# Layer-normalised cross-attention and mixture-of-experts layers with residuals, four batches

A Trainium2 kernel in raw Bass, and a series of changes to it. Each change is traced through the code, then its result is given.

The kernel runs four layers over `B = 4` batches of 512 rows, keeping the residual stream in `xs`: a cross-attention, an expert layer with a capacity, a second cross-attention and a grouped expert layer. Each engine has its own instruction stream, and all call the same `phases`, which does `first(b)` for every batch and then software-pipelines `step_a` to `step_d`, working on a new batch beside the previous one. `ln` is shared out: the vector engine computes statistics and `xn`, GpSimd the power for `rstd`, the tensor engine the transposes into `ps[0]`, and the scalar engine the copies to `lnT` and `lnTf`. The eight PSUM banks `ps[0]` to `ps[7]` and scratch such as `mv`, `xn`, `rec0` and `q1T` are reused across batches. Order between engines comes only from explicit semaphores, whose thresholds are linear in the batch index.

## The inputs

The reference program's inputs, by name, type and shape:

~~~text
x: float32 [4, 512, 128]
ctx_768: float32 [4, 154, 96]
L0_xattn_Wq: float32 [128, 128]
L0_xattn_bq: float32 [128]
L0_xattn_Wk: float32 [96, 128]
L0_xattn_bk: float32 [128]
L0_xattn_Wv: float32 [96, 128]
L0_xattn_bv: float32 [128]
L0_xattn_Wo: float32 [128, 128]
L0_xattn_bo: float32 [128]
L0_ffn_wg: float32 [128, 8]
L0_ffn_W: float32 [8, 128, 128]
L0_ffn_b: float32 [8, 128]
L1_xattn_Wq: float32 [128, 512]
L1_xattn_Wk: float32 [96, 512]
L1_xattn_Wv: float32 [96, 512]
L1_xattn_Wo: float32 [512, 128]
L1_xattn_bo: float32 [128]
L1_ffn_gate_w: float32 [16, 128]
L1_ffn_bias_e: float32 [16]
L1_ffn_up_w: float32 [16, 64, 128]
L1_ffn_down_w: float32 [16, 128, 64]
L1_ffn_shared_up: float32 [256, 128]
L1_ffn_shared_down: float32 [128, 256]
~~~

## The kernel

This version passes the check below. Parts that the changes do not touch are left out, as marked.

~~~python
from contextlib import ExitStack
import concourse.bass as bass
from concourse import mybir
ALU = mybir.AluOpType
ACT = mybir.ActivationFunctionType
AX = mybir.AxisListType.X
F32 = mybir.dt.float32
BF16 = mybir.dt.bfloat16
U32 = mybir.dt.uint32
P = 128
B = 4
NQ = 512
QT = NQ // P
NK = 154
DC = 96
D = 128
H0, HD0 = 16, 8
GH = 4
CH = 5
ROWS = GH * NK
PAIRS0 = H0 // 2
SCALE0 = HD0 ** -0.5
TERMS = [(0, 0), (0, 1), (0, 2), (1, 0), (1, 1), (2, 0)]
KR = len(TERMS) * 2 * HD0
KM = KR + 2
ODD = 52
PW = 3 * P
# ... lines 28 to 31 left out
FIRST = [128 * j // NK for j in range(CH)]
WIDE = [min(128 * j + 127, ROWS - 1) // NK - FIRST[j] + 1 for j in range(CH)]
E0 = 8
CAP = B * NQ // E0
E1 = 16
NG = 4
HT = 10
RT = 8
UPS = [[0, 1, 2], [3, 4, 5], [6, 7], [8, 9]]
PAD = -1.0e30
HIT = 1.0e30
EPS = 1e-5
def build(nc, x, ctx, wk0, bk0, wv0, bv0, wq0, bq0, wo0, bo0, wg, we, be,
          wq1, wk1, wv1, wo1, bo1, gate_w, bias_e, up_w, down_w, sup_w, sdown_w,
          cf, cb, kones, out):
    qd = nc.dram_tensor("q_parts", [3, P, B, NQ], BF16, kind="Internal").ap()
    kd = nc.dram_tensor("k_parts", [3, P, B, NK], BF16, kind="Internal").ap()
    es = ExitStack()
    with es:
        def sb(name, shape, dt=F32):
            return es.enter_context(nc.sbuf_tensor(name, shape, dt))
        cfs = sb("consts_f", [P, cf.shape[1]])
        cbs = sb("consts_b", [P, cb.shape[1]], BF16)
        ident = cfs[:, 0:P]
        headmask = cfs[:, P:P + CH * GH].rearrange("p (j a) -> p j a", a=GH)
        winmask = cfs[:, P + 20:P + 30].rearrange("p (j w) -> p j w", w=2)
        minus_half = cfs[:, P + 30:P + 34]
        identb = cbs[:, 0:P]
        before = cbs[:, P:2 * P]
        onesb = cbs[:, 2 * P:3 * P]
        sel8 = cbs[:, 3 * P:11 * P].rearrange("p (e c) -> p e c", c=P)
        sel48 = cbs[:, 11 * P:19 * P].rearrange("p (e c) -> p e c", c=P)
        pt0 = sb("pt0", [P, 4, NQ])
        ao0 = sb("ao0", [P, QT, D])
# ... lines 66 to 94 left out
        qp = sb("qp", [P, 3, NQ], BF16)
        big = sb("big", [P, B * PAIRS0 * NQ // 2])
        qst = big[0:KM, :].bitcast(BF16).rearrange("p (b r n) -> p b r n", b=B, r=PAIRS0)
        keys = sb("keys", [P, B * PAIRS0 * PW // 2])
        kst = keys[0:KM, :].bitcast(BF16).rearrange("p (b r c) -> p b r c", b=B, r=PAIRS0)
        v0 = sb("v0", [P, B, CH, 4, GH, HD0 + 1])
        k1 = sb("k1", [P, B, PAIRS1, 2, NK])
# ... lines 102 to 113 left out
        pt1 = work[:, 2 * G1 * CH * P:].rearrange("p (t c) -> p t c", t=2)
        rec1 = sb("rec1", [P, G1, GH])
        ao1 = big[:, 14 * NQ:15 * NQ]
        aoT1 = big[:, 15 * NQ:16 * NQ].rearrange("p (c n) -> p c n", n=P)
# ... lines 118 to 126 left out
        lex = sb("lex", [P, QT, E1])
        tick = sb("tick", [P, 2])
        col = sb("col", [P, QT])
        col2 = sb("col2", [P, QT])
# ... lines 131 to 150 left out
        ps = [es.enter_context(nc.psum_tensor(f"ps{n}", [P, 512], F32)) for n in range(8)]
        s = {n: es.enter_context(nc.semaphore(n)) for n in (
            "ld_ctx ld_x ld_cf ld_cb ld_b ld_w0 ld_w1 ld_nat ld_kones zeros padded ones_row kst_free "
            "ctxT_ps ctxT_in pads k0_ps k0_f k0_hi k0_r k0_mid k0_r2 k0_lo k_wr k_st c_pad k1_ps k1_lo k1_hi "
            "ctx4_in v_ps0 v_ps1 v0_in v1_in v_ones wt_ps wt_in "
            "q0_ps q0_f q0_hi q0_r q0_mid q0_r2 q0_lo q_wr q_st "
            "a_mp a_mx a_mT a_negm a_nm_st a_s a_exp a_pv a_rec a_nrm a_at a_ate a_op "
            "b_lg b_c b_sh b_ex b_mask b_pre b_loc b_keep b_kT b_kTb b_kTf b_bc b_mx b_mm b_bias "
            "c_q1 c_q1e c_qk c_mx c_sub c_tr c_exp c_pv c_rec c_nrm c_at c_ate c_op "
            "d_lg d_ex d_c d_c3 d_cTp d_cT d_up d_cb d_r d_g d_h d_dn out_wr "
            "xb0 xb2 r0 r1 r2 r3").split()}
        for k in range(4):
            for n in ("ln_st", "ln_ag", "ln_ve", "ln_rs", "ln_xn", "ln_xT", "ln_T"):
                s[f"{n}{k}"] = es.enter_context(nc.semaphore(f"{n}{k}"))
        s["ln_Tf1"] = es.enter_context(nc.semaphore("ln_Tf1"))
        s["ln_Tf3"] = es.enter_context(nc.semaphore("ln_Tf3"))
        def full(b, per, n, ring):
            return b * per + max(n + 1 - ring, 0)
        def phases(eng, first, step_a, step_b, step_c, step_d):
            first(0)
            with eng.Fori(1, B) as b:
                first(b)
            for step in (step_a, step_b, step_c, step_d):
                for i in range(QT):
                    step(0, None, i)
                for i in range(QT):
                    step(1, 0, i)
                with eng.Fori(2, B) as b:
                    for i in range(QT):
                        step(b, b - 1, i)
                for i in range(QT):
                    step(None, B - 1, i)
        RESID = {1: ("r0", 1), 2: ("r1", QT), 3: ("r2", QT)}
        block = es.enter_context(nc.Block())
        @block.sync
        def _(sp):
            sp.dma_start(ctxa, ctx.rearrange("b k c -> k b c")[0:P]).then_inc(s["ld_ctx"], 16)
            sp.dma_start(ctxb, ctx.rearrange("b k c -> k b c")[P:NK]).then_inc(s["ld_ctx"], 16)
            sp.dma_start(cfs[:], cf).then_inc(s["ld_cf"], 16)
            sp.dma_start(xs[:], x.rearrange("b (t p) d -> p (b t) d", p=P)).then_inc(s["ld_x"], 16)
# ... lines 191 to 199 left out
            sp.wait_ge(s["zeros"], 1)
            sp.wait_ge(s["k_wr"], 48)
            for t, (_, part) in enumerate(TERMS):
                for a in range(2):
                    for odd in range(2):
                        at = (t * 2 + a) * HD0
                        o = odd * ODD + a * NK
                        src = kd[part].rearrange("(r o a d) b k -> o a d b r k", o=2, a=2, d=HD0)[odd, a]
                        for b in range(B):
                            sp.dma_start(kst[at:at + HD0, b, odd:PAIRS0:2, o:o + NK],
                                         src[:, b]).then_inc(s["k_st"], 16)
            sp.dma_start(kst[KR:KM].rearrange("p b (r o) c -> p (b r) (o c)", o=2),
                         kones.unsqueeze(1).broadcast_to([2, B * PAIRS0 // 2, 2 * PW])).then_inc(s["ld_kones"], 16)
            def first(b):
                for n, have in enumerate(("q0_hi", "q0_mid", "q0_lo")):
                    sp.wait_ge(s[have], b + 1)
                    sp.dma_start(qd[n][:, b, :], qp[:, n, :]).then_inc(s["q_wr"], 16)
                sp.wait_ge(s["q_wr"], 48 * b + 48)
                for t, (part, _) in enumerate(TERMS):
                    sp.dma_start(qst[16 * t:16 * t + 16, b, :, :],
                                 qd[part].rearrange("(r q) b n -> q b r n", q=16)[:, b]).then_inc(s["q_st"], 16)
            def step_a(new, old, i):
                if new is not None and i == QT - 1:
                    sp.wait_ge(s["a_negm"], new + 1)
                    for a in range(2):
                        sp.dma_start(qst[KR + a:KR + a + 1, new, :, :],
                                     negm[a:H0:2, :]).then_inc(s["a_nm_st"], 16)
            def nothing(new, old, i):
                pass
            def step_d(new, old, i):
                if old is not None and i == QT - 1:
                    sp.wait_ge(s["r3"], old + 1)
                    sp.dma_start(out.rearrange("(b t p) d -> b p t d", b=B, p=P)[old],
                                 xs[:].rearrange("p (b t) d -> p b t d", b=B)[:, old]).then_inc(s["out_wr"], 16)
            phases(sp, first, step_a, nothing, nothing, step_d)
            sp.wait_ge(s["out_wr"], 16 * B)
        @block.gpsimd
        def _(pool):
# ... lines 238 to 240 left out
            def ln(k, b):
                pool.wait_ge(s[f"ln_ve{k}"], b + 1)
                nc.gpsimd.tensor_tensor(rstd[:, b, :], ve[:, b, :], minus_half, ALU.pow).then_inc(s[f"ln_rs{k}"], 1)
            def add_bias(k, b, bias, done):
                pool.wait_ge(s[f"ln_xn{k}"], QT * b + QT)
                xb = xs[:].rearrange("p (b t) d -> p b t d", b=B)[:, b]
                nc.gpsimd.tensor_tensor(xb, xb, bias[:].unsqueeze(1).broadcast_to([P, QT, D]), ALU.add)\
                    .then_inc(s[done], 1)
            pool.wait_ge(s["ld_b"], 48)
            def first(b):
                ln(0, b)
                pool.wait_ge(s["q0_hi"], b + 1)
                nc.gpsimd.tensor_tensor(qr, qf, qp[:, 0, :], ALU.subtract).then_inc(s["q0_r"], 1)
                pool.wait_ge(s["q0_mid"], b + 1)
                pool.wait_ge(s["q_wr"], 48 * b)
                nc.gpsimd.tensor_tensor(qp[:, 2, :], qr, qp[:, 1, :], ALU.subtract).then_inc(s["q0_lo"], 1)
                add_bias(0, b, bo0s, "xb0")
            def step_a(new, old, i):
                pass
            def step_b(new, old, i):
                if new is not None and i == 0:
                    ln(1, new)
            def step_c(new, old, i):
                if new is not None and i == 0:
                    ln(2, new)
                    add_bias(2, new, bo1s, "xb2")
            def step_d(new, old, i):
                if old is not None:
                    for j in ([0] if i == 0 else []) + ([i + 1] if i + 1 < QT else []):
                        for t in UPS[j]:
                            pool.wait_ge(s["d_r"], HT * old + t + 1)
                            pool.wait_ge(s["d_dn"], HT * old)
                            if t < RT:
                                pool.wait_ge(s["d_g"], RT * old + t + 1)
                            nc.gpsimd.tensor_tensor(hh[:, t, :], gg[:, t % 4, :] if t < RT else rr[:, t % 5, :],
                                                    rr[:, t % 5, :], ALU.mult).then_inc(s["d_h"], 1)
                if new is not None and i == 0:
                    ln(3, new)
            phases(pool, first, step_a, step_b, step_c, step_d)
        @block.scalar
        def _(act):
            for dst, src in ((wk0s[0:DC], wk0), (wk0s[DC:DC + 1], bk0.unsqueeze(0)), (wq0s[:], wq0),
                             (bq0s[:], bq0.unsqueeze(1)), (wv0s[0:DC], wv0), (wv0s[DC:DC + 1], bv0.unsqueeze(0)),
                             (wo0s[:], wo0)):
                act.dma_start(dst, src).then_inc(s["ld_w0"], 16)
            act.dma_start(cbs[:], cb).then_inc(s["ld_cb"], 16)
            for dst, src in ((wgs[:], wg), (bes[:], be), (nat_we, we.rearrange("e f h -> f e h")),
                             (nat_up, up_w.rearrange("(t u) i h -> (u i) t h", u=2)),
                             (nat_dn.rearrange("p t (u i) -> p t u i", u=2),
                              down_w.rearrange("(t u) d i -> d t u i", u=2)),
                             (nat_sup, sup_w.rearrange("(t p) h -> p t h", p=P)),
                             (nat_sdn, sdown_w.rearrange("d (t i) -> d t i", i=P)), (nat_gw, gate_w)):
                act.dma_start(dst, src).then_inc(s["ld_nat"], 16)
            for n in range(2):
                act.wait_ge(s["ctxT_ps"], n + 1)
                nc.scalar.activation(ctxT[0:DC, n * 2 * NK:(n + 1) * 2 * NK], ps[2 + n][0:DC, 0:2 * NK], ACT.Copy)\
                    .then_inc(s["ctxT_in"], 1)
            act.wait_ge(s["k0_f"], 2)
# ... lines 299 to 316 left out
            def lnT_out(k, b):
                act.wait_ge(s[f"ln_xT{k}"], b + 1)
                if k == 0:
                    act.wait_ge(s["q0_ps"], b)
                    nc.scalar.activation(lnTf[:], ps[0][:], ACT.Copy).then_inc(s["ln_T0"], 1)
                    return
                nc.scalar.activation(lnT[:, b, :], ps[0][:], ACT.Copy).then_inc(s[f"ln_T{k}"], 1)
                if k != 2:
                    act.wait_ge(s["b_lg" if k == 1 else "d_lg"], b)
                    nc.scalar.activation(lnTf[:], ps[0][:], ACT.Copy).then_inc(s[f"ln_Tf{k}"], 1)
            def first(b):
                lnT_out(0, b)
                act.wait_ge(s["q0_f"], b + 1)
                act.wait_ge(s["q_wr"], 48 * b)
                nc.scalar.activation(qp[:, 0, :], qf, ACT.Copy).then_inc(s["q0_hi"], 1)
                act.wait_ge(s["q0_r"], b + 1)
                nc.scalar.activation(qp[:, 1, :], qr, ACT.Copy).then_inc(s["q0_mid"], 1)
                act.wait_ge(s["v_ps1"], b + 1)
                for j in range(CH):
                    bank, at = ((6, 0), (6, 256), (7, 0), (7, 256), (6, 128))[j]
                    v = ps[bank][:, at:at + G1 * WIDE[j] * HD1].rearrange("p (g w d) -> p g w d", g=G1, w=WIDE[j])
                    for w in range(WIDE[j]):
                        nc.scalar.activation(v1[:, b, j, :, w, 0:HD1], v[:, :, w, :], ACT.Copy,
                                             scale=winmask[:, j, w:w + 1]).then_inc(s["v1_in"], 1)
            def step_a(new, old, i):
                if old is not None:
# ... lines 343 to 347 left out
                    if i == QT - 1:
                        act.wait_ge(s["a_at"], old + 1)
                        nc.scalar.activation(aoT0[:], ps[1][:], ACT.Copy).then_inc(s["a_ate"], 1)
                if new is not None and i == QT - 1:
                    act.wait_ge(s["a_mT"], new + 1)
                    act.wait_ge(s["a_nm_st"], 32 * new)
# ... lines 354 to 368 left out
            def step_c(new, old, i):
                def q1_out(b, i):
                    act.wait_ge(s["c_q1"], QT * b + i + 1)
                    act.wait_ge(s["c_qk"], 16 * b + 4 * i)
                    nc.scalar.activation(q1T.rearrange("p r n -> p (r n)"), ps[0][:], ACT.Copy).then_inc(s["c_q1e"], 1)
                def exps(b, i):
                    for u in range(3):
                        n = 3 * i + u
                        c = 512 if u < 2 else 256
                        act.wait_ge(s["c_tr"], 12 * b + n + 1)
                        act.wait_ge(s["c_pv"], full(b, 2 * QT, 2 * i + 1, 4))
                        nc.scalar.activation(pt1[:, i % 2, 512 * u:512 * u + c], ps[4 + n % 2][:, 0:c], ACT.Exp,
                                             scale=SCALE1).then_inc(s["c_exp"], 1)
                if old is not None:
# ... lines 383 to 390 left out
                    if i < QT - 2:
                        q1_out(old, i + 2)
                if new is not None and i == 0:
                    lnT_out(2, new)
            def step_d(new, old, i):
# ... lines 396 to 401 left out
                if new is not None:
# ... lines 403 to 408 left out
                    if i == 3:
                        act.wait_ge(s["d_cTp"], new + 1)
                        nc.scalar.activation(cT[:, new, :], ps[0][:, 0:256].bitcast(BF16), ACT.Copy)\
                            .then_inc(s["d_cT"], 1)
            phases(act, first, step_a, step_b, step_c, step_d)
        @block.tensor
        def _(pe):
# ... lines 416 to 454 left out
            pe.wait_ge(s["k1_hi"], 8)
            pe.wait_ge(s["ld_cb"], 16)
            def ln(k, b):
                for i in range(QT):
                    pe.wait_ge(s[f"ln_xn{k}"], QT * b + i + 1)
                    last = nc.tensor.transpose(ps[0][:, i * P:(i + 1) * P], xn[:, i, :], ident)
                last.then_inc(s[f"ln_xT{k}"], 1)
            def first(b):
                pe.wait_ge(s["ln_T0"], b)
                ln(0, b)
                pe.wait_ge(s["ln_T0"], b + 1)
                pe.wait_ge(s["q0_f"], b)
                mm(ps[1][:], wq0s[:], lnTf[:], start=True, stop=True).then_inc(s["q0_ps"], 1)
                pe.wait_ge(s["ctx4_in"], b + 1)
                pe.wait_ge(s["v0_in"], CH * b)
                for j in range(CH):
                    last = mm(ps[4 + j // 4][:, j % 4 * P:j % 4 * P + P], ctx4[:, j * P:(j + 1) * P], wv0s,
                              start=True, stop=True)
                last.then_inc(s["v_ps0"], 1)
                pe.wait_ge(s["v1_in"], 8 * b)
                for j in (0, 4, 1, 2, 3):
                    bank, at = ((6, 0), (6, 256), (7, 0), (7, 256), (6, 128))[j]
                    n = WIDE[j] * HD1
                    rhs = wv1s.rearrange("p (g c) -> p g c", g=G1)[:, :, FIRST[j] * HD1:FIRST[j] * HD1 + n]
                    last = mm(ps[bank][:, at:at + G1 * n].rearrange("p (g c) -> p g c", g=G1),
                              ctx4[0:DC, j * P:(j + 1) * P], rhs, start=True, stop=True)
                last.then_inc(s["v_ps1"], 1)
            PARTS = [[(0, 0)], [(0, P)], [(0, 2 * P), (1, 0)], [(1, P)], [(1, 2 * P)]]
            def step_a(new, old, i):
                def maxima(p):
                    n = PAIRS0 * i + p
                    o = p % 2 * ODD
                    pe.wait_ge(s["a_mx"], full(new, PAIRS0 * QT, n, 2))
                    mm(ps[2 + p % 2][:, 0:2 * NK], qst[0:KR, new, p, i * P:(i + 1) * P],
                       kst[0:KR, new, p, o:o + 2 * NK], start=True, stop=True).then_inc(s["a_mp"], 1)
                def scores(j):
                    n = CH * i + j
                    pe.wait_ge(s["a_exp"], full(old, CH * 4, n, 2))
                    for q, (e, c) in enumerate(PARTS[j]):
                        last = mm(ps[4 + n % 2][:], kst[:, old, 2 * i + e, c:c + P], qst[:, old, 2 * i + e, :],
                                  start=(q == 0), stop=(q == len(PARTS[j]) - 1))
                    last.then_inc(s["a_s"], 1)
                def values(j):
                    n = CH * i + j
                    pe.wait_ge(s["a_exp"], CH * 4 * old + n + 1)
                    if j == 0:
                        pe.wait_ge(s["a_nrm"], full(old, 4, i, 2))
                    for q in range(QT):
                        last = mm(ps[6 + i % 2][:, 36 * q:36 * q + 36], pt0[:, n % 4, q * P:(q + 1) * P],
                                  v0[:, old, j, i].rearrange("p a d -> p (a d)"),
                                  start=(j == 0 and q == 0), stop=(j == CH - 1), skip_group_check=True)
                    last.then_inc(s["a_pv"], 1)
                if new is not None and i == 0:
                    pe.wait_ge(s["q_st"], 96 * new + 96)
                    if old is None:
                        pe.wait_ge(s["k_st"], 16 * 24 * B)
                        pe.wait_ge(s["wt_in"], 9)
                        pe.wait_ge(s["ln_T0"], B)
                        pe.wait_ge(s["q0_f"], B)
                        pe.wait_ge(s["v0_in"], CH * B)
                        pe.wait_ge(s["v1_in"], 8 * B)
                if old is not None and i == 0:
                    pe.wait_ge(s["a_nm_st"], 32 * old + 32)
                    pe.wait_ge(s["ld_kones"], 16)
                    pe.wait_ge(s["v_ones"], B)
                order = [[0, 1], [2, 3], [4, 5], [6], [7]]
                if old is not None:
# ... lines 522 to 531 left out
                if i == QT - 1:
                    if old is not None:
                        pe.wait_ge(s["a_nrm"], 4 * old + 4)
                        pe.wait_ge(s["r0"], old)
                        for q in range(QT):
                            last = nc.tensor.transpose(ps[1][:, q * P:(q + 1) * P], ao0[:, q, :], ident)
                        last.then_inc(s["a_at"], 1)
                    if new is not None:
                        pe.wait_ge(s["a_mx"], PAIRS0 * QT * (new + 1))
                        pe.wait_ge(s["a_negm"], new)
                        for q in range(QT):
# ... lines 543 to 550 left out
            def step_b(new, old, i):
                def spread(e):
                    pe.wait_ge(s["b_mx"], full(old, E0, e, 2))
                    mm(ps[4 + e % 2][:], sel8[:, e, :], cT[:, old, :], start=True, stop=True).then_inc(s["b_bc"], 1)
                if old is not None:
                    if i == 0:
                        if isinstance(old, int):
                            pass
                        pe.wait_ge(s["b_kTb"], old + 1)
# ... lines 560 to 566 left out
                        last.then_inc(s["b_bias"], 1)
                    if i < QT - 1:
                        spread(2 * i + 2)
                        spread(2 * i + 3)
                    for e in (2 * i, 2 * i + 1):
                        pe.wait_ge(s["b_mx"], E0 * old + e + 1)
                        for q in range(QT):
                            last = mm(ps[6][:, q * P:(q + 1) * P], mxr[:, e % 4, q * P:(q + 1) * P], weT[:, e, :],
                                      start=False, stop=(e == E0 - 1), skip_group_check=True)
                        last.then_inc(s["b_mm"], 1)
                if new is not None:
                    if i == 0:
                        if old is None:
                            pe.wait_ge(s["r0"], B)
                            pe.wait_ge(s["a_negm"], B)
                        pe.wait_ge(s["b_kTf"], new)
                        ln(1, new)
                    if i == 1:
                        pe.wait_ge(s["ln_Tf1"], new + 1)
                        for q in range(QT):
                            last = mm(ps[0][:, q * E0:(q + 1) * E0], lnTf[:, q * P:(q + 1) * P], wgs[:],
                                      start=True, stop=True)
                        last.then_inc(s["b_lg"], 1)
                    if i == 2:
                        pe.wait_ge(s["b_mask"], new + 1)
                        mm(ps[0][:, 0:QT * E0], before, mk[:].rearrange("p t e -> p (t e)"),
                           start=True, stop=False, skip_group_check=True)
                        for q in range(QT):
                            last = mm(ps[0][:, (q + 1) * E0:(QT + 1) * E0].rearrange("p (t e) -> p t e", e=E0),
                                      onesb, mk[:, q:q + 1, :].broadcast_to([P, QT - q, E0]),
                                      start=False, stop=(q == QT - 1), skip_group_check=True)
                        last.then_inc(s["b_pre"], 1)
# ... lines 599 to 603 left out
            def step_c(new, old, i):
                def queries(b, i):
                    pe.wait_ge(s["ln_T2"], b + 1)
                    pe.wait_ge(s["c_q1e"], QT * b + i)
                    for p in range(PAIRS1):
                        last = mm(ps[0][:, p * P:(p + 1) * P], wq1s[:, p * P:(p + 1) * P],
                                  lnT[:, b, i * P:(i + 1) * P], start=True, stop=True)
                    last.then_inc(s["c_q1"], 1)
                def scores(b, i):
                    pe.wait_ge(s["c_q1e"], QT * b + i + 1)
                    for p in range(PAIRS1):
                        n = PAIRS1 * i + p
                        pe.wait_ge(s["c_sub"], full(b, 16, n, 2))
                        mm(ps[2 + p % 2][:, 0:2 * NK], q1T[:, p, :], k1[:, b, p].rearrange("p a k -> p (a k)"),
                           start=True, stop=True).then_inc(s["c_qk"], 1)
                def turn(b, i):
                    pe.wait_ge(s["c_sub"], 16 * b + 4 * i + 4)
                    for u in range(3):
                        n = 3 * i + u
                        pe.wait_ge(s["c_exp"], full(b, 12, n, 2))
                        for c in range(4 if u < 2 else 2):
                            last = nc.tensor.transpose(ps[4 + n % 2][:, c * P:(c + 1) * P],
                                                       s1[:, i % 2, (4 * u + c) * P:(4 * u + c + 1) * P], ident)
                        last.then_inc(s["c_tr"], 1)
                def values(b, i):
                    for g in range(G1):
                        pe.wait_ge(s["c_nrm"], full(b, 2 * QT, 2 * i + g, 2))
                        for j in range(CH):
                            c = CH * g + j
                            pe.wait_ge(s["c_exp"], 12 * b + 3 * i + c // 4 + 1)
                            f, w = FIRST[j], WIDE[j]
                            last = mm(ps[6 + g][:, f * 65:(f + w) * 65], pt1[:, i % 2, c * P:(c + 1) * P],
                                      v1[:, b, j, g, 0:w, :].rearrange("p w d -> p (w d)"),
                                      start=(j == 0), stop=(j == CH - 1), skip_group_check=True)
                        last.then_inc(s["c_pv"], 1)
# ... lines 639 to 650 left out
                    pe.wait_ge(s["c_nrm"], 2 * QT * old + 2 * i + 2)
                    pe.wait_ge(s["r2"], QT * old + i)
                    for c in range(4):
                        last = nc.tensor.transpose(ps[1][:, c * P:(c + 1) * P], ao1[:, c * P:(c + 1) * P], ident)
                    last.then_inc(s["c_at"], 1)
                    if i < QT - 2:
                        queries(old, i + 2)
                    pe.wait_ge(s["c_ate"], QT * old + i + 1)
                    for c in range(4):
                        last = mm(ps[1][:, 0:D], aoT1[:, c, :], wo1s[:, c, :], start=(c == 0), stop=(c == 3))
                    last.then_inc(s["c_op"], 1)
                if new is not None and i == 0:
                    if old is None:
                        pe.wait_ge(s["r1"], QT * B)
                    else:
                        pe.wait_ge(s["c_q1e"], QT * old + 3)
                    ln(2, new)
                if new is not None and old is not None and i == 0:
                    pe.wait_ge(s["ln_T2"], new + 1)
            def step_d(new, old, i):
                def up(t):
                    pe.wait_ge(s["d_r"], full(old, HT, t, 2))
                    mm(ps[2 + t % 2][:], upT[:, t, :], lnT[:, old, :], start=True, stop=True).then_inc(s["d_up"], 1)
                    if t < RT:
                        pe.wait_ge(s["d_g"], full(old, RT, t, 2))
                        mm(ps[4 + t % 2][:], sel48[:, t, :], cT[:, old, :], start=True, stop=True).then_inc(s["d_cb"], 1)
                if old is not None:
# ... lines 678 to 681 left out
                        pe.wait_ge(s["r3"], old)
                    if i < QT - 1:
                        for t in UPS[i + 1]:
                            up(t)
                    for t in UPS[i]:
                        pe.wait_ge(s["d_h"], HT * old + t + 1)
                        for q in range(QT):
                            last = mm(ps[6][:, q * P:(q + 1) * P], hh[:, t, q * P:(q + 1) * P], dnT[:, t, :],
                                      start=(t == 0 and q == 0), stop=(t == HT - 1), skip_group_check=True)
                        last.then_inc(s["d_dn"], 1)
                if new is not None:
                    if i == 0:
                        if old is None:
                            pe.wait_ge(s["r2"], QT * B)
                        pe.wait_ge(s["d_cT"], new)
                        ln(3, new)
                    if i == 1:
                        pe.wait_ge(s["ln_Tf3"], new + 1)
                        for q in range(QT):
                            last = mm(ps[0][:, q * E1:(q + 1) * E1], lnTf[:, q * P:(q + 1) * P], gateT[:],
                                      start=True, stop=True)
                        last.then_inc(s["d_lg"], 1)
                    if i == 3:
                        pe.wait_ge(s["d_c3"], new + 1)
                        for q in range(QT):
                            last = nc.tensor.transpose(ps[0][:, 64 * q:64 * q + 64].bitcast(BF16), part[:, q, :], identb)
                        last.then_inc(s["d_cTp"], 1)
            phases(pe, first, step_a, step_b, step_c, step_d)
        @block.vector
        def _(dve):
            tt, ts, stt = nc.vector.tensor_tensor, nc.vector.tensor_scalar, nc.vector.scalar_tensor_tensor
            v = nc.vector
            class Chain:
                def __init__(self, name, base, per):
                    self.sem, self.base, self.per, self.n = s[name], base * per, per, 0
                def __call__(self, ins):
                    self.n += 1
                    ins.then_inc(self.sem, 1)
                    dve.wait_ge(self.sem, self.base + self.n)
                def add(self, ins):
                    self.n += 1
                    ins.then_inc(self.sem, 1)
                def wait(self):
                    dve.wait_ge(self.sem, self.base + self.n)
                def hold(self):
                    self.add(v.memset(tick[:, 1:2], 0.0))
            v.memset(ctxT[DC:DC + 1, :], 1.0).then_inc(s["ones_row"], 1)
            v.memset(ctx4[:, ROWS:CH * P], 0.0)
# ... lines 730 to 732 left out
            v.memset(ein[:], PAD)
            v.memset(carry[:, 0, :], 0.0).then_inc(s["pads"], 1)
            for n in range(2):
                dve.wait_ge(s["k0_ps"], n + 1)
# ... lines 737 to 745 left out
                v.tensor_copy(k1[64:P, 2 * h:2 * h + 2, p, 1, :],
                              ps[4 + n % 4][64:P, 0:2 * NK].rearrange("p (b k) -> p b k", b=2)).then_inc(s["k1_hi"], 1)
            dve.wait_ge(s["ld_cf"], 16)
            for b in range(B):
                v.tensor_copy(v0[:, b, :, :, :, HD0], headmask.unsqueeze(2).broadcast_to([P, CH, 4, GH]))
                v.tensor_copy(v1[:, b, :, :, :, HD1], winmask.unsqueeze(2).broadcast_to([P, CH, G1, 2]))\
                    .then_inc(s["v_ones"], 1)
            dve.wait_ge(s["ld_x"], 16)
            dve.wait_ge(s["ctxT_in"], 2)
            dve.wait_ge(s["ones_row"], 1)
            dve.wait_ge(s["ld_w0"], 112)
            dve.wait_ge(s["ld_b"], 48)
            dve.wait_ge(s["pads"], 1)
            def ln(k, b):
                xb = xs[:].rearrange("p (b t) d -> p b t d", b=B)[:, b]
                if k:
                    name, per = RESID[k]
                    dve.wait_ge(s[name], per * b + per)
                dve.wait_ge(s[f"ln_xn{k}"], QT * b)
                if k and isinstance(b, int) and b == 0:
                    dve.wait_ge(s[f"ln_xn{k - 1}"], QT * B)
                    dve.wait_ge(s[f"ln_xT{k - 1}"], B)
                for i in range(QT):
                    v.bn_stats(st[:, i, :], xb[:, i, :]).then_inc(s[f"ln_st{k}"], 1)
                dve.wait_ge(s[f"ln_st{k}"], QT * b + QT)
                v.memset(tick[:, 0:1], 0.0).then_inc(s[f"ln_ag{k}"], 1)
                for i in range(QT):
                    v.bn_aggr(mv[:, i, :], st[:, i, :]).then_inc(s[f"ln_ag{k}"], 1)
                dve.wait_ge(s[f"ln_ag{k}"], (QT + 1) * b + QT + 1)
                ts(ve[:, b, :], mv[:, :, 1], EPS, None, ALU.add).then_inc(s[f"ln_ve{k}"], 1)
                dve.wait_ge(s[f"ln_rs{k}"], b + 1)
                dve.wait_ge(s[f"ln_xT{k}"], b)
                for i in range(QT):
                    ts(xn[:, i, :], xb[:, i, :], mv[:, i, 0:1], rstd[:, b, i:i + 1], ALU.subtract, ALU.mult)\
                        .then_inc(s[f"ln_xn{k}"], 1)
            def first(b):
                ln(0, b)
                dve.wait_ge(s["v_ps1"], b)
                v.tensor_copy(ctx4[:, 0:ROWS].rearrange("p (a k) -> p a k", a=GH),
                              ctxT[:].rearrange("p (b k) -> p b k", b=B)[:, b].unsqueeze(1)
                              .broadcast_to([DC + 1, GH, NK])).then_inc(s["ctx4_in"], 1)
                dve.wait_ge(s["q0_ps"], b + 1)
                dve.wait_ge(s["q0_r"], b)
                dve.wait_ge(s["q0_hi"], b)
                ts(qf, ps[1][:], bq0s[:], None, ALU.add).then_inc(s["q0_f"], 1)
                dve.wait_ge(s["v_ps0"], b + 1)
                for j in range(CH):
                    src = ps[4 + j // 4][:, j % 4 * P:j % 4 * P + P]
                    tt(v0[:, b, j, :, :, 0:HD0], src.rearrange("p (g a d) -> p g a d", g=4, a=GH),
                       headmask[:, j, :].unsqueeze(1).unsqueeze(3).broadcast_to([P, 4, GH, HD0]), ALU.mult)\
                        .then_inc(s["v0_in"], 1)
            def step_a(new, old, i):
                if new is not None:
                    for p in range(PAIRS0):
                        dve.wait_ge(s["a_mp"], PAIRS0 * QT * new + PAIRS0 * i + p + 1)
                        if p == 0 and i == 0:
                            dve.wait_ge(s["a_mT"], new)
                        v.reduce_max(mx[:, i, 2 * p:2 * p + 2],
                                     ps[2 + p % 2][:, 0:2 * NK].rearrange("p (a k) -> p a k", a=2), AX)\
                            .then_inc(s["a_mx"], 1)
                if old is not None:
                    dve.wait_ge(s["a_pv"], 4 * CH * old + CH * i + CH)
                    o = ps[6 + i % 2][:, 0:QT * 36].rearrange("p (q a d) -> p q a d", q=QT, a=GH)
                    dve.wait_ge(s["a_nrm"], 4 * old + i)
                    v.reciprocal(rec0[:], o[:, :, :, HD0]).then_inc(s["a_rec"], 1)
                    dve.wait_ge(s["a_rec"], 4 * old + i + 1)
                    dve.wait_ge(s["a_at"], old)
                    tt(ao0[:].rearrange("p q (g a d) -> p q g a d", g=4, a=GH)[:, :, i], o[:, :, :, 0:HD0],
                       rec0[:].unsqueeze(3).broadcast_to([P, QT, GH, HD0]), ALU.mult).then_inc(s["a_nrm"], 1)
                    if i == QT - 1:
                        dve.wait_ge(s["a_op"], old + 1)
                        dve.wait_ge(s["xb0"], old + 1)
                        xb = xs[:].rearrange("p (b t) d -> p b (t d)", b=B)[:, old]
                        tt(xb, ps[1][:], xb, ALU.add).then_inc(s["r0"], 1)
            def step_b(new, old, i):
                if old is not None:
# ... lines 822 to 836 left out
                if i == 1:
# ... lines 838 to 840 left out
                    c(v.reduce_max(col[:], lg, AX))
                    tt(lsh[:, :, 0:E0], lg, col[:].unsqueeze(2).broadcast_to([P, QT, E0]), ALU.subtract)\
                        .then_inc(s["b_sh"], 1)
                    dve.wait_ge(s["b_ex"], new + 1)
                    c(v.tensor_reduce(col[:], lex[:, :, 0:E0], AX, ALU.add))
                    c(v.reciprocal(col2[:], col[:]))
                    c(tt(pin[:, :, 0:E0], lex[:, :, 0:E0], col2[:].unsqueeze(2).broadcast_to([P, QT, E0]), ALU.mult))
                    c.hold()
                    for q in range(QT):
# ... lines 850 to 859 left out
                if i == 2:
                    dve.wait_ge(s["b_pre"], new + 1)
                    pre = ps[0][:, 0:(QT + 1) * E0].rearrange("p (t e) -> p t e", e=E0)
                    tt(loc[:], pre[:, 0:QT, :], carry[:, new, :].unsqueeze(1).broadcast_to([P, QT, E0]), ALU.add)\
                        .then_inc(s["b_loc"], 1)
                    tt(carry[:, new + 1, :], pre[:, QT, :], carry[:, new, :], ALU.add).then_inc(s["b_loc"], 1)
                    dve.wait_ge(s["b_loc"], 2 * new + 2)
                    stt(km, loc[:], float(CAP), mk[:], ALU.is_lt, ALU.mult).then_inc(s["b_keep"], 1)
            def step_c(new, old, i):
                def shift(b, i):
                    for p in range(PAIRS1):
                        n = PAIRS1 * i + p
                        dve.wait_ge(s["c_qk"], 16 * b + n + 1)
                        raw = ps[2 + p % 2][:, 0:2 * NK].rearrange("p (a k) -> p a k", a=2)
                        dve.wait_ge(s["c_sub"], full(b, 16, n, 4))
                        v.reduce_max(mx1[:, p, :], raw, AX).then_inc(s["c_mx"], 1)
                        dve.wait_ge(s["c_mx"], 16 * b + n + 1)
                        dve.wait_ge(s["c_tr"], full(b, 12, 3 * i + 2, 6))
                        at = p // 2 * CH * P + p % 2 * 2 * NK
                        tt(s1[:, i % 2, at:at + 2 * NK].rearrange("p (a k) -> p a k", a=2), raw,
                           mx1[:, p, :].unsqueeze(2).broadcast_to([P, 2, NK]), ALU.subtract).then_inc(s["c_sub"], 1)
                if i == 0 and old is None:
                    v.memset(s1.rearrange("p t (g c) -> p t g c", g=G1)[:, :, :, ROWS:CH * P], 0.0)\
                        .then_inc(s["c_pad"], 1)
                if old is not None:
# ... lines 885 to 888 left out
                    for g in range(G1):
                        dve.wait_ge(s["c_pv"], 2 * QT * old + 2 * i + g + 1)
                        o = ps[6 + g][:, 0:GH * 65].rearrange("p (a d) -> p a d", a=GH)
                        dve.wait_ge(s["c_nrm"], full(old, 2 * QT, 2 * i + g, 2))
                        v.reciprocal(rec1[:, g, :], o[:, :, HD1]).then_inc(s["c_rec"], 1)
                        dve.wait_ge(s["c_rec"], 2 * QT * old + 2 * i + g + 1)
                        dve.wait_ge(s["c_at"], QT * old + i)
                        tt(ao1[:, 256 * g:256 * g + 256].rearrange("p (a d) -> p a d", a=GH), o[:, :, 0:HD1],
                           rec1[:, g, :].unsqueeze(2).broadcast_to([P, GH, HD1]), ALU.mult).then_inc(s["c_nrm"], 1)
                    dve.wait_ge(s["c_op"], QT * old + i + 1)
                    dve.wait_ge(s["xb2"], old + 1)
                    xb = xs[:].rearrange("p (b t) d -> p b t d", b=B)[:, old, i]
                    tt(xb, ps[1][:, 0:D], xb, ALU.add).then_inc(s["r2"], 1)
                if new is not None and i == 0:
                    ln(2, new)
            def step_d(new, old, i):
# ... lines 905 to 920 left out
                if i == 1:
# ... lines 922 to 924 left out
                    c(v.reciprocal(sco[:], lex[:]))
                    c(tt(scb[:], sco[:], biases[:].unsqueeze(1).broadcast_to([P, QT, E1]), ALU.add))
                    sg = scb[:].rearrange("p t (g e) -> p (t g) e", g=NG)
                    c(tt(two[:, :, 0:3], sg[:, :, 0:3], sg[:, :, 1:4], ALU.add))
# ... lines 929 to 941 left out
                    c(tt(cw[:].rearrange("p t (g e) -> p t g e", g=NG), scb[:].rearrange("p t (g e) -> p t g e", g=NG),
                         gm[:].unsqueeze(3).broadcast_to([P, QT, NG, E1 // NG]), ALU.mult))
                    c(ts(ein[:, :, 0:E1], cw[:], 0.0, None, ALU.add))
                    c.hold()
# ... lines 946 to 992 left out
_INS = ["x", "ctx_768", "L0_xattn_Wk", "L0_xattn_bk", "L0_xattn_Wv", "L0_xattn_bv", "L0_xattn_Wq", "L0_xattn_bq",
# ... lines 994 to 996 left out
def kernel(**inputs):
# ... lines 998 to 1003 left out
    for name in _INS:
        a = _np.ascontiguousarray(inputs[name])
        arrays[f"in_{name}"] = a
        args.append(nc.dram_tensor(f"in_{name}", a.shape, _mybir.dt.from_np(a.dtype), kind="ExternalInput").ap())
    for name, a in zip(("const_f", "const_b", "const_k"), _consts()):
        arrays[name] = a
        args.append(nc.dram_tensor(name, a.shape, _mybir.dt.from_np(a.dtype), kind="ExternalInput").ap())
    args.append(nc.dram_tensor("out", (B * NQ, D), F32, kind="ExternalOutput").ap())
# ... lines 1012 to 1015 left out
~~~

## The check

Each version is built for the chip and then run in the instruction-level simulator with its race detector on. The run must end, and the outputs must be finite and agree with the reference within bounds. A version can fail by a data race (a PSUM bank conflict among them), a semaphore race, a deadlock, NaN or inf, wrong values, a read of memory that it has not written, or a refusal by the build. The simulator fills memory that was never written with NaN and refuses most reads of bytes that still belong to an earlier tile.

## Change 1, to the kernel above

~~~diff
--- before.py
+++ after.py
@@ -167,15 +167,12 @@
         def full(b, per, n, ring):
             return b * per + max(n + 1 - ring, 0)
         def phases(eng, first, step_a, step_b, step_c, step_d):
-            first(0)
-            with eng.Fori(1, B) as b:
+            with eng.Fori(0, B) as b:
                 first(b)
             for step in (step_a, step_b, step_c, step_d):
                 for i in range(QT):
                     step(0, None, i)
-                for i in range(QT):
-                    step(1, 0, i)
-                with eng.Fori(2, B) as b:
+                with eng.Fori(1, B) as b:
                     for i in range(QT):
                         step(b, b - 1, i)
                 for i in range(QT):
@@ -506,7 +503,7 @@
                     last.then_inc(s["a_pv"], 1)
                 if new is not None and i == 0:
                     pe.wait_ge(s["q_st"], 96 * new + 96)
-                    if old is None:
+                    if isinstance(new, int):
                         pe.wait_ge(s["k_st"], 16 * 24 * B)
                         pe.wait_ge(s["wt_in"], 9)
                         pe.wait_ge(s["ln_T0"], B)
@@ -576,7 +573,7 @@
                         last.then_inc(s["b_mm"], 1)
                 if new is not None:
                     if i == 0:
-                        if old is None:
+                        if isinstance(new, int):
                             pe.wait_ge(s["r0"], B)
                             pe.wait_ge(s["a_negm"], B)
                         pe.wait_ge(s["b_kTf"], new)
@@ -660,7 +657,7 @@
                         last = mm(ps[1][:, 0:D], aoT1[:, c, :], wo1s[:, c, :], start=(c == 0), stop=(c == 3))
                     last.then_inc(s["c_op"], 1)
                 if new is not None and i == 0:
-                    if old is None:
+                    if isinstance(new, int):
                         pe.wait_ge(s["r1"], QT * B)
                     else:
                         pe.wait_ge(s["c_q1e"], QT * old + 3)
@@ -691,7 +688,7 @@
                         last.then_inc(s["d_dn"], 1)
                 if new is not None:
                     if i == 0:
-                        if old is None:
+                        if isinstance(new, int):
                             pe.wait_ge(s["r2"], QT * B)
                         pe.wait_ge(s["d_cT"], new)
                         ln(3, new)
@@ -755,16 +752,11 @@
             dve.wait_ge(s["ones_row"], 1)
             dve.wait_ge(s["ld_w0"], 112)
             dve.wait_ge(s["ld_b"], 48)
-            dve.wait_ge(s["pads"], 1)
             def ln(k, b):
                 xb = xs[:].rearrange("p (b t) d -> p b t d", b=B)[:, b]
                 if k:
                     name, per = RESID[k]
                     dve.wait_ge(s[name], per * b + per)
-                dve.wait_ge(s[f"ln_xn{k}"], QT * b)
-                if k and isinstance(b, int) and b == 0:
-                    dve.wait_ge(s[f"ln_xn{k - 1}"], QT * B)
-                    dve.wait_ge(s[f"ln_xT{k - 1}"], B)
                 for i in range(QT):
                     v.bn_stats(st[:, i, :], xb[:, i, :]).then_inc(s[f"ln_st{k}"], 1)
                 dve.wait_ge(s[f"ln_st{k}"], QT * b + QT)
~~~

The change folds the peeled `first(0)` and `step(1, 0, i)` calls into their `Fori` loops, rewrites four tensor-engine gates to `isinstance(new, int)`, and removes the vector engine's `pads` wait and three `ln_xn`/`ln_xT` waits. Two things are to be checked: whether `ln` writes `mv` and `xn` only after their earlier readers finish, and whether the memsets of `carry` and `ein` finish before they are read.

`mv` is read by `ts(ve[:, b, :], mv[:, :, 1], ...)` and by the four writes of `xn`; the next `ln` rewrites it with `v.bn_aggr`. Before that write the engine waits for `ln_st{k}` at `QT * b + QT`, the completion of four `bn_stats` issued behind those reads. The Trainium skill's PSUM page calls the VectorE queue strict FIFO, so the reads are over. `xn` is read by PE's transposes. Within a layer `dve.wait_ge(s[f"ln_xT{k}"], b)` covers them. Across layers the vector engine has already waited for `q0_ps` at 4, `b_pre` at 4 or `c_op` at 16, each counted by a matmul issued after the old layer's last transposes, and matmuls complete in program order.

The memsets of `ein` and `carry[:, 0, :]` are issued before `first`. `carry` is read in `step_b`, and `ein` is written again in `step_d`, on the same queue. Both come behind the first `ln_st0` wait at 4, whose `bn_stats` follow the memsets, so both memsets have finished. The gates see an integer `new` only in `step(0, None, i)`, exactly where `old is None`.

Verdict: it passes the check.

Result: the version passed the check.

## Change 2, on top of change 1

~~~diff
--- before.py
+++ after.py
@@ -752,11 +752,16 @@
             dve.wait_ge(s["ones_row"], 1)
             dve.wait_ge(s["ld_w0"], 112)
             dve.wait_ge(s["ld_b"], 48)
+            dve.wait_ge(s["pads"], 1)
             def ln(k, b):
                 xb = xs[:].rearrange("p (b t) d -> p b t d", b=B)[:, b]
                 if k:
                     name, per = RESID[k]
                     dve.wait_ge(s[name], per * b + per)
+                dve.wait_ge(s[f"ln_xn{k}"], QT * b)
+                if k and isinstance(b, int):
+                    dve.wait_ge(s[f"ln_xn{k - 1}"], QT * B)
+                    dve.wait_ge(s[f"ln_xT{k - 1}"], B)
                 for i in range(QT):
                     v.bn_stats(st[:, i, :], xb[:, i, :]).then_inc(s[f"ln_st{k}"], 1)
                 dve.wait_ge(s[f"ln_st{k}"], QT * b + QT)
~~~

The change restores the vector engine's `pads` wait and the `ln_xn`/`ln_xT` waits in `ln`, with the cross-layer pair now gated by `k and isinstance(b, int)`, without `b == 0`. Two things are to be checked: whether the `ln_xn{k}` wait at `QT * b` orders each write of `mv` after the previous batch's reads, and whether the `ln_xn{k - 1}` and `ln_xT{k - 1}` totals are reachable wherever `b` is a Python integer.

The four writes of `xn` per batch are the last readers of `mv`, and each increments `ln_xn{k}`. At batch `b`, `dve.wait_ge(s[f"ln_xn{k}"], QT * b)` asks for 0, 4, 8 or 12, all the increments of the batches before. The other reader, `ts(ve[:, b, :], mv[:, :, 1], ...)`, stands ahead of them in the same FIFO queue. `v.bn_aggr` comes after this wait, so each write of `mv` follows the previous batch's reads. The engine's own earlier instructions supply the count, so the wait can be met.

In `phases`, `first` and the middle steps receive a `Fori` register, so an integer batch reaches `ln` only through `step(0, None, i)`. The pair therefore runs at `ln(k, 0)`, when layer `k - 1` has gone through all four batches. `ln_xn{k - 1}` then has 4 × 4 = 16 increments issued. PE's fourth `ln_xT{k - 1}` precedes the matmul behind `q0_ps` at 4, `b_pre` at 4 or `c_op` at 16, each already awaited by the vector engine. Both totals are reachable. The `pads` wait asks for 1, which the `carry` memset supplies.

Verdict: it passes the check.

Result: the version passed the check.

## Change 3, on top of change 2

~~~diff
--- before.py
+++ after.py
@@ -167,12 +167,15 @@
         def full(b, per, n, ring):
             return b * per + max(n + 1 - ring, 0)
         def phases(eng, first, step_a, step_b, step_c, step_d):
-            with eng.Fori(0, B) as b:
+            first(0)
+            with eng.Fori(1, B) as b:
                 first(b)
             for step in (step_a, step_b, step_c, step_d):
                 for i in range(QT):
                     step(0, None, i)
-                with eng.Fori(1, B) as b:
+                for i in range(QT):
+                    step(1, 0, i)
+                with eng.Fori(2, B) as b:
                     for i in range(QT):
                         step(b, b - 1, i)
                 for i in range(QT):
~~~

The change peels `first(0)` and `step(1, 0, i)` out of their loops again, leaving the `isinstance(new, int)` and `isinstance(b, int)` gates as they are. Two things are to be checked: whether `ln(2, 1)` in `step_c` overwrites `ps[0]` only after `q1_out` has read it, and whether every total awaited by the integer gates at batch 1 is reached without later work by the waiting engine.

In `step_c(1, 0, 0)` PE issues `queries(0, 2)`, which waits for `c_q1e` at 2, fills `ps[0]` and raises `c_q1` to 3. ACT answers with `q1_out(0, 2)`, which reads all of `ps[0]` into `q1T` and counts that read as the third `c_q1e`. PE goes on to `c_ate` at 1. In ACT's `step_c` only `lnT_out(2, new)` follows `q1_out`, so that `c_ate` is counted ahead of the read. At `if isinstance(new, int):` `new` is now the integer 1, so PE waits for `r1` at 16, reached long before, and the `else` branch with `c_q1e` at `QT * old + 3` = 3 is skipped. `ln(2, 1)` waits for `ln_xn2` from 5 upward, and the vector engine's `ln(2, 1)` does not depend on `q1_out`.

The other totals at batch 1, such as `r0` 4, `a_negm` 4, `r2` 16 and the `ln_xn`/`ln_xT` pair at 16 and 4, were met by the same engine at batch 0, so nothing blocks. PE thus transposes into `ps[0]` while ACT may still read that bank, which the Trainium skill's PSUM page makes a hardware collision.

Verdict: it fails with a data race.

Result: the version failed with a data race.

~~~text
PsumBankConflict: PSUM bank conflict (core 0): PE WRITE(ps0) and the earlier Activation READ(ps0) both use PSUM bank 0, partitions 0-31, and nothing orders them: the earlier instruction is Activation instruction #200 and engine PE is only synchronized with Activation instructions through #199. Two engines may not access one 2048-byte PSUM bank within the same 32-partition quadrant at the same time, reads included and whether or not their bytes overlap (here partitions 0-127 on Activation and 0-127 on PE): the bank is one single-ported RAM per partition and the hardware does not arbitrate. On trn2 the NEFF runs to completion and NRT reports TRAINIUM_NC_ERROR_TYPE_PSUM_COLLISION (NRT_EXEC_COMPLETED_WITH_ERR, code 1004), a colliding read can return corrupted data and a colliding Activation or DVE write is mostly dropped; measured for every pairing of a PE write, an Activation read or write and a DVE read or write in one block, clean across quadrants and across banks. Order the two with a semaphore wait, or put them on different banks. (neuron-cc's scheduler fences such pairs, in a pass concourse does not run; Tile serializes the accesses to each PSUM bank.)
[cut]
~~~

## Change 4, on top of change 2

~~~diff
--- before.py
+++ after.py
@@ -765,10 +765,10 @@
                 for i in range(QT):
                     v.bn_stats(st[:, i, :], xb[:, i, :]).then_inc(s[f"ln_st{k}"], 1)
                 dve.wait_ge(s[f"ln_st{k}"], QT * b + QT)
-                v.memset(tick[:, 0:1], 0.0).then_inc(s[f"ln_ag{k}"], 1)
+                v.memset(rec1[:, 0, 0:1], 0.0)
                 for i in range(QT):
                     v.bn_aggr(mv[:, i, :], st[:, i, :]).then_inc(s[f"ln_ag{k}"], 1)
-                dve.wait_ge(s[f"ln_ag{k}"], (QT + 1) * b + QT + 1)
+                dve.wait_ge(s[f"ln_ag{k}"], QT * b + QT)
                 ts(ve[:, b, :], mv[:, :, 1], EPS, None, ALU.add).then_inc(s[f"ln_ve{k}"], 1)
                 dve.wait_ge(s[f"ln_rs{k}"], b + 1)
                 dve.wait_ge(s[f"ln_xT{k}"], b)
@@ -803,7 +803,6 @@
                 if old is not None:
                     dve.wait_ge(s["a_pv"], 4 * CH * old + CH * i + CH)
                     o = ps[6 + i % 2][:, 0:QT * 36].rearrange("p (q a d) -> p q a d", q=QT, a=GH)
-                    dve.wait_ge(s["a_nrm"], 4 * old + i)
                     v.reciprocal(rec0[:], o[:, :, :, HD0]).then_inc(s["a_rec"], 1)
                     dve.wait_ge(s["a_rec"], 4 * old + i + 1)
                     dve.wait_ge(s["a_at"], old)
~~~

The change points the memset in `ln` at `rec1` without an increment, lowers the `ln_ag` threshold to `QT * b + QT`, and drops the `a_nrm` wait before the `rec0` reciprocal. Two things are to be checked: whether each reciprocal overwrites `rec0` only after the previous multiply has read it, and whether the memset of `rec1[:, 0, 0:1]` is ordered against `step_c`'s reads and writes of `rec1`.

In `step_a` the reciprocal writes `rec0`, and the multiply into `ao0` reads it and increments `a_nrm`. In `step_a(None, 3, 0)` that multiply is the 13th. The next vector instruction is the reciprocal of `step_a(None, 3, 1)`, behind `a_pv` at 60 + 5 + 5 = 70. PE's `values(0)` for `i = 1` waits for `a_nrm` at `full(3, 4, 1, 2)` = 12, so `a_pv` can reach 70 with the 13th multiply unfinished. `a_rec` at 13 covers the instructions up to the reciprocal before it, not the multiply. While `new` is set, eight `reduce_max` and their `a_mp`/`a_mx` exchange separate the two; this drain has none. The Trainium skill's VectorE page says the DRAIN between instructions is no data-visibility fence, so queue order does not replace a wait.

The memset of `rec1` in `ln(2, new)` comes after `c_op` at `QT * old + 1`, for which PE waited on both `c_nrm` multiplies. The next write of `rec1` comes after `ln_ag2` at `QT * b + QT`, counted by four `bn_aggr` behind the memset. That place is ordered. `rec0` is overwritten with its previous read unordered.

Verdict: it fails with a data race.

Result: the version failed with a data race.

~~~text
RaceCondition: Single-core race (core 0)
WRITE(rec0) without proper synchronization with prior op READ(rec0) which is DVE instruction #268, but this WRITE is only synchronized with DVE instructions through #267.
Prior Instruction I-4166 : DVE TensorTensor wait:S[a_at]>=3 out=[dt.float32@ao0_set:[[512, 128], [128, 4], [1, 32]]] in=[dt.float32@ps6_set:[[512, 128], [9, 16], [1, 8]], dt.float32@rec0_set:[[16, 128], [1, 16], [0, 8]]] op=AluOpType.mult  update:S[a_nrm]++1
Current Instruction I-4168 : DVE Reciprocal wait:S[a_pv]>=70 out=[dt.float32@rec0_set:[[16, 128], [1, 16]]] in=[dt.float32@ps7_set+8:[[512, 128], [9, 16]]]  update:S[a_rec]++1
~~~

## Change 5, to the kernel above

~~~diff
--- before.py
+++ after.py
@@ -506,7 +506,7 @@
                     last.then_inc(s["a_pv"], 1)
                 if new is not None and i == 0:
                     pe.wait_ge(s["q_st"], 96 * new + 96)
-                    if old is None:
+                    if isinstance(new, int):
                         pe.wait_ge(s["k_st"], 16 * 24 * B)
                         pe.wait_ge(s["wt_in"], 9)
                         pe.wait_ge(s["ln_T0"], B)
@@ -576,7 +576,7 @@
                         last.then_inc(s["b_mm"], 1)
                 if new is not None:
                     if i == 0:
-                        if old is None:
+                        if isinstance(new, int):
                             pe.wait_ge(s["r0"], B)
                             pe.wait_ge(s["a_negm"], B)
                         pe.wait_ge(s["b_kTf"], new)
@@ -691,7 +691,7 @@
                         last.then_inc(s["d_dn"], 1)
                 if new is not None:
                     if i == 0:
-                        if old is None:
+                        if isinstance(new, int):
                             pe.wait_ge(s["r2"], QT * B)
                         pe.wait_ge(s["d_cT"], new)
                         ln(3, new)
@@ -762,7 +762,7 @@
                     name, per = RESID[k]
                     dve.wait_ge(s[name], per * b + per)
                 dve.wait_ge(s[f"ln_xn{k}"], QT * b)
-                if k and isinstance(b, int) and b == 0:
+                if k and isinstance(b, int):
                     dve.wait_ge(s[f"ln_xn{k - 1}"], QT * B)
                     dve.wait_ge(s[f"ln_xT{k - 1}"], B)
                 for i in range(QT):
~~~

The change gates the tensor engine's phase-entry waits in `step_a`, `step_b` and `step_d`, and the vector engine's cross-layer waits in `ln`, on an integer batch index, so they also run at batch 1. Two things are to be checked: whether the totals on `r0`, `a_negm` and `r2` are reachable at that point, and whether `ln(k, 1)` can meet its `ln_xn{k - 1}` and `ln_xT{k - 1}` waits.

`step_b(0, None, 0)` already waits, under `old is None`, for `r0` at 4 and `a_negm` at 4, and `step_d(0, None, 0)` for `r2` at 16. PE reaches `step_b(1, 0, 0)` and `step_d(1, 0, 0)` after those. `r0` gets one increment per batch in `step_a`, and `r2` gets `QT` = 4 per batch in `step_c`; PE has issued all its work of those phases by then. Increments only add, so the repeated waits pass. The gate in `step_a` repeats in the same way: `k_st`, `wt_in`, `ln_T0` 4, `q0_f` 4, `v0_in` 20 and `v1_in` 32 were all awaited at batch 0.

The vector engine's `ln(k, 0)` runs before `ln(k, 1)` in the same step function, and its `b == 0` case has waited for `ln_xn{k - 1}` at 16 and `ln_xT{k - 1}` at 4. `ln(k, 1)` asks for the same numbers on the same queue, so it can meet both. `step_c` keeps `old is None`: at batch 1 it takes the `else` branch and waits for `c_q1e` at 3 before `ln(2, 1)` writes `ps[0]`.

Verdict: it passes the check.

Result: the version passed the check.

## Change 6, on top of change 2

~~~diff
--- before.py
+++ after.py
@@ -167,7 +167,8 @@
         def full(b, per, n, ring):
             return b * per + max(n + 1 - ring, 0)
         def phases(eng, first, step_a, step_b, step_c, step_d):
-            with eng.Fori(0, B) as b:
+            first(0)
+            with eng.Fori(1, B) as b:
                 first(b)
             for step in (step_a, step_b, step_c, step_d):
                 for i in range(QT):
~~~

The change peels `first(0)` out of its loop, which now runs from 1, and leaves the step loops starting at 1. Two things are to be checked: whether reuse of `qp`, `qf` and `ctx4` between `first(0)` and the first looped `first(b)` is ordered by `q_wr`, `q0_r`, `q0_hi` and `v_ps1`, and whether the `isinstance` gates select the same waits in `ln(0, 0)` and the steps.

`first(0)` counts three `q_wr` DMAs of 16, so 48. In the first looped call ACT waits for `q_wr` at `48 * b` = 48 before writing `qp[:, 0, :]`, and GpSimd waits for 48 before `qp[:, 2, :]`. ACT's write of `qp[:, 1, :]` follows its own 48 wait. `qf` is read by ACT, counted on `q0_hi`, and by GpSimd, counted on `q0_r`; the vector engine waits for both at 1 before it writes `qf` again. `ctx4` is read by the matmuls behind `v_ps0` and then `v_ps1`. Matmuls complete in program order, so `v_ps1` at 1 covers both sets before the `tensor_copy` into `ctx4`. With `b` = 0 these thresholds are 0, right for buffers that no earlier batch has used, and all three are ordered.

In `ln(0, 0)` the batch is now an integer, but `if k and isinstance(b, int):` is false for `k` = 0, so it makes the same waits as with a register. The steps still run as `step(0, None, i)`, a loop from 1, and `step(None, B - 1, i)`. Their integer gates therefore fire at batch 0 alone, as in the version it starts from.

Verdict: it passes the check.

Result: the version passed the check.
